# A change to a kernel

A Trainium2 kernel in raw Bass. Each change is traced through the code before it is run; then its result is given, and at the end why.

## The inputs

The reference program's inputs, by name, type and shape:

~~~text
x: float32 [512, 512]
src: int32 [16896]
dst: int32 [16896]
edge_type_2: int32 [16896]
L0_gnn_Wq: float32 [512, 512]
L0_gnn_bq: float32 [512]
L0_gnn_Wk: float32 [512, 512]
L0_gnn_bk: float32 [512]
L0_gnn_Wv: float32 [512, 512]
L0_gnn_bv: float32 [512]
L0_gnn_Wo: float32 [512, 512]
L0_gnn_bo: float32 [512]
L0_gnn_W1: float32 [512, 1024]
L0_gnn_b1: float32 [1024]
L0_gnn_W2: float32 [1024, 512]
L0_gnn_b2: float32 [512]
L0_gnn_g1: float32 [512]
L0_gnn_be1: float32 [512]
L0_gnn_g2: float32 [512]
L0_gnn_be2: float32 [512]
L1_gnn_lin_W: float32 [512, 512]
L1_gnn_lin_b: float32 [512]
L1_gnn_lin_a: float32 [512]
L1_gnn_conv_W1: float32 [2, 512, 512]
L1_gnn_conv_b1: float32 [2, 512]
L1_gnn_conv_a: float32 [2]
L1_gnn_conv_W2: float32 [2, 512, 512]
L1_gnn_conv_b2: float32 [2, 512]
L1_gnn_bn_gamma: float32 [2, 512]
L1_gnn_bn_beta: float32 [2, 512]
L2_gnn_W: float32 [512, 512]
L2_gnn_b: float32 [512]
L3_gnn_basis1: float32 [30, 512, 512]
L3_gnn_att1: float32 [2, 30]
L3_gnn_gate_w1: float32 [2, 512, 1]
L3_gnn_root1: float32 [512, 512]
L3_gnn_bias1: float32 [512]
L3_gnn_basis2: float32 [30, 512, 512]
L3_gnn_att2: float32 [2, 30]
L3_gnn_gate_w2: float32 [2, 512, 1]
L3_gnn_root2: float32 [512, 512]
L3_gnn_bias2: float32 [512]
~~~

## The kernel

This version passes the check below. Parts that the changes do not touch are left out, as marked.

~~~python
from contextlib import ExitStack
import concourse.bass as bass
import numpy as np
from concourse import mybir
F32 = mybir.dt.float32
F32R = mybir.dt.float32r
BF16 = mybir.dt.bfloat16
F16 = mybir.dt.float16
I32 = mybir.dt.int32
ALU = mybir.AluOpType
ACT = mybir.ActivationFunctionType
P = 128
N = 512
D = 512
C = D // P
HEADS = 8
HD = D // HEADS
# ... lines 18 to 33 left out
RELS = 2
KB = C * BASES
Q = RELS * C
COLT = 4
UNITS = P // COLT
BATCH = 4
BATCHES = UNITS // BATCH
# ... lines 41 to 53 stand in the diff
    COLS[_name] = sum(n for _, n in COLS.values()), _n
NCOLS = sum(n for _, n in COLS.values())
def build(nc, x, src, dst, etype, weights, rows, cols, alphas, att, basis, scratch, out):
    with ExitStack() as ctx:
        def sb(name, shape, dt=F32):
            return ctx.enter_context(nc.sbuf_tensor(name, shape, dt))
        names = {}
        def sem(name):
            if name not in names:
                names[name] = ctx.enter_context(nc.semaphore(name))
            return names[name]
        bank = [ctx.enter_context(nc.psum_tensor(f"bank{i}", [P, N], F32)) for i in range(8)]
        def places(first, then):
            with ExitStack() as early:
                a = [early.enter_context(nc.sbuf_tensor(*t)) for t in first]
            return a + [ctx.enter_context(nc.sbuf_tensor(*t)) for t in then]
# ... lines 70 to 77 stand in the diff
            [("vr", [P, C, D], F32), ("adjT", [P, C, N], F32)],
            [("G0_hi", [P, C, D], F32R), ("G0_lo", [P, C, D], F32R)])
        s01, gated0_hi, gated0_lo = places(
            [("s01", [P, 2 * C, D], F32)],
            [("gated0_hi", [P, C, D], F32R), ("gated0_lo", [P, C, D], F32R)])
        s0, s1 = s01[:, 0:C, :], s01[:, C:2 * C, :]
        bring, w_hi, w_lo = places(
            [("bring", [P, BATCH, COLT, D], F32)],
            [("w_hi", [P, 2 * C, D], F32R), ("w_lo", [P, 2 * C, D], F32R)])
# ... lines 87 to 94 stand in the diff
             ("unused", [P, 2 * C * D - C * N // 2 - C * N // 2 - 11 * ECH], F32)],
            [("gated1_hi", [P, C, D], F32R), ("gated1_lo", [P, C, D], F32R)])
        x_hi, x_lo = gated1_hi, gated1_lo
# ... lines 98 to 119 left out
            at = COLS[name][0]
            return colsb[:, at + i:at + i + n]
# ... lines 122 to 135 stand in the diff
            return 2 * C + 2 * c + use - 1 if use in (2, 3) else use * C + c + 1
        def blk(t, c):
            return slice(c * t, (c + 1) * t)
        with nc.Block() as block:
            @block.sync
            def _(sp):
# ... lines 142 to 168 left out
                for c in range(C):
                    sp.wait_ge(sem("rel1_out_sum"), c + 1)
                    sp.dma_start(out[:, c, :], hr[:, c, :]).then_inc(sem("out_stored"), 16)
                sp.wait_ge(sem("out_stored"), 16 * C)
            @block.gpsimd
            def _(pool):
                pool.memset(attw[:, :, :], 0.0).then_inc(sem("att_zero"), 1)
                pool.iota(iota[:, :], [[1, N]], base=0, channel_multiplier=0,
                          allow_small_or_imprecise_dtypes=True).then_inc(sem("iota"), 1)
                pool.memset(zeros[:, :], 0.0).then_inc(sem("zeros"), 1)
                pool.memset(ones[:, :], 1.0).then_inc(sem("ones"), 1)
                pool.memset(ident[:, :], 0.0).then_inc(sem("ident0"), 1)
# ... lines 181 to 196 stand in the diff
                    pool.dma_start(row(name), rows[i, :].partition_broadcast(P)).then_inc(
                        sem(f"row_slot{i % RSLOTS}_loaded"), 16)
                def load_w(layer):
                    for par in range(2):
                        pool.wait_ge(sem(f"w_stored{par}"), (layer + 1) * (BATCHES // 2) * COLT * 16)
# ... lines 202 to 223 stand in the diff
            @block.scalar
            def _(act):
# ... lines 226 to 228 left out
                def relu_norm(use, c, done):
                    root(use, c)
                    act.wait_ge(sem(f"nbias{use}"), c + 1)
                    act.activation(hr[:, c, :], xr[:, c, :], ACT.Relu, scale=st(use, c, 9),
                                   bias=st(use, c, 10)).then_inc(sem(done), 1)
# ... lines 234 to 243 stand in the diff
                        b = u // BATCH
                        act.wait_ge(sem("basis_used"), u + 1)
                        if b >= 2 and u % BATCH == 0:
                            act.wait_ge(sem(f"w_stored{b % 2}"), (b // 2) * COLT * 16)
                        act.copy(stage[:, b % 2, u % BATCH, :], bank[6 + u % 2][:, :]).then_inc(
                            sem("stage_ready"), 1)
                def qk_take(t):
                    which, c = divmod(t, C)
                    if which == 0:
                        act.wait_ge(sem("bq8"), 1)
                        act.wait_ge(sem("q_psum"), c + 1)
                        act.activation(qT[:, c, :], bank[c][:, :], ACT.Identity, scale=HD ** -0.5,
                                       bias=bq8[:, c:c + 1]).then_inc(sem("q"), 1)
                    else:
                        take("k", kT[:, c, :], c, col("bk", c))
                def distances(i):
# ... lines 260 to 262 left out
                    act.activation(distance[:, i % 2, :], iota[:, 0:P], ACT.Abs, scale=-1.0,
                                   bias=dst_lo[:, n:n + 1]).then_inc(sem("distance"), 1)
# ... lines 265 to 297 left out
                for it in range(2 * C):
                    for half in range(2):
                        act.wait_ge(sem("centred"), 2 * it + half + 1)
# ... lines 301 to 306 stand in the diff
                    act.copy(s0[:, c, :], bank[c][:, :]).then_inc(sem("ao"), 1)
                root(1, 0)
                root(1, 1)
                turn("adjT", adjT, 0)
                turn("adjT", adjT, 1)
                root(1, 2)
                turn("adjT", adjT, 2)
# ... lines 314 to 331 stand in the diff
                                   bias=st(4 + l, c, 11)).then_inc(sem(f"bn{l}"), 1)
                def x3_hi(c):
                    act.wait_ge(sem("x3_psum"), c + 1)
# ... lines 335 to 344 stand in the diff
                    root(4 + l, 1)
                    batch_norm(l, 0)
                    take(f"c2_{l}", s1[:, 2, :], 2, col("c2b", l * C + 2))
                    root(4 + l, 2)
                    batch_norm(l, 1)
                    take(f"c2_{l}", s1[:, 3, :], 3, col("c2b", l * C + 3))
                    if l == 0:
                        batch_norm(0, 2)
                        root(4, 3)
                        x3_hi(0)
# ... lines 355 to 366 stand in the diff
                        root(5, 3)
# ... lines 368 to 373 left out
                for c in range(C):
# ... lines 375 to 377 left out
                    act.activation(hr[:, c, :], xr[:, c, :], ACT.Relu, scale=gcn_s[:, c, 3:4],
                                   bias=gcn_s[:, c, 4:5]).then_inc(sem("h_gcn"), 1)
                    act.wait_ge(sem("h_gcn"), c + 1)
                    act.copy(x_hi[:, c, :], hr[:, c, :]).then_inc(sem("h_gcn_hi"), 1)
# ... lines 382 to 388 stand in the diff
                    act.activation(gate[:, layer, c, :], bank[4 + c % 2][:, 0:RELS], ACT.Sigmoid).then_inc(
                        sem("sigmoid"), 1)
                def gated(layer, c):
                    act.wait_ge(sem("sigmoid"), layer * C + c + 1)
                    for rel, g in enumerate((gated0_hi, gated1_hi)):
                        act.activation(g[:, c, :], hr[:, c, :], ACT.Copy,
                                       scale=gate[:, layer, c, rel:rel + 1]).then_inc(sem("gated_hi"), 1)
                def G_hi(layer, rel):
                    for c in range(C):
                        act.wait_ge(sem(f"G{rel}_psum"), layer * C + c + 1)
                        act.copy((G0_hi, G1_hi)[rel][:, c, :], bank[rel * C + c][:, :]).then_inc(sem("G_hi"), 1)
                def split_w(layer, rel):
                    if layer:
                        act.wait_ge(sem("rel_psum"), C)
                    else:
# ... lines 404 to 409 stand in the diff
                                   bias=st(7, c, 10)).then_inc(sem("h_rel0"), 1)
# ... lines 411 to 413 left out
                turn("relT0", hT, 0)
# ... lines 415 to 448 left out
            def _(dve):
                steps = [0]
                def step(ins):
                    steps[0] += 1
                    ins.then_inc(sem("dve_step"), 1)
                    return steps[0]
                def after(n):
                    dve.wait_ge(sem("dve_step"), n)
# ... lines 457 to 496 left out
                    dve.wait_ge(sem("v_psum"), c + 1)
# ... lines 498 to 557 left out
                NH = N // 2
# ... lines 559 to 561 left out
                def take_scores(it, half):
                    half_n, m = divmod(it, C)
                    if it >= 2 and half == 0:
                        dve.wait_ge(sem("pv_used"), it - 1)
                    if it < C:
                        dve.wait_ge(sem("mask"), m + 1)
                    for q in range(2 * half, 2 * half + 2):
                        h0 = 4 * (q // 2) + q % 2
                        dve.wait_ge(sem("scores_psum"), it * 4 + q + 1)
                        dve.tensor_tensor(scores_of(it)[:, h0:h0 + 3:2, :],
# ... lines 572 to 577 stand in the diff
                for it in range(2 * C):
                    sc = scores_of(it)
                    dve.wait_ge(sem("scores"), 4 * it + 4)
                    if it:
                        dve.wait_ge(sem("probs"), it)
# ... lines 583 to 601 left out
                def affine_norm(use, t, c, g, be, dest, done):
                    dve.wait_ge(sem("var_inverse"), norms(use, c))
# ... lines 604 to 609 stand in the diff
                dve.wait_ge(sem("ident"), 1)
                for c in range(C):
                    after(step(dve.tensor_tensor(qT[:, c, :], cnt[:, 0, c, :], cnt[:, 1, c, :], ALU.add)))
                    dve.tensor_tensor(qT[:, c, blk(P, c)], qT[:, c, blk(P, c)], ident[:, :],
                                      ALU.add).then_inc(sem("adj"), 1)
# ... lines 615 to 621 left out
                for c in range(C):
                    dve.wait_ge(sem("o_psum"), c + 1)
                    dve.wait_ge(sem("h_plus_bo"), c + 1)
                    after(step(dve.tensor_tensor(vr[:, c, :], bank[c][:, :], hr[:, c, :], ALU.add)))
# ... lines 626 to 631 stand in the diff
                for c in range(C):
                    dve.wait_ge(sem("h0"), c + 1)
                    dve.tensor_tensor(xr[:, c, :], xr[:, c, :], row("be2"), ALU.add).then_inc(sem("x_plus"), 1)
                dve.wait_ge(sem("adjT"), C)
                for c in range(C):
                    dve.tensor_copy(adjT_r[:, c, :], adjT[:, c, :]).then_inc(sem("adjT_r"), 1)
                def split(x, c, done):
# ... lines 639 to 645 stand in the diff
                    norm_stats(2, hr[:, c, :], c)
                    dve.wait_ge(sem("x_plus"), c + 1)
                    affine_norm(2, hr[:, c, :], c, "g2", xr[:, c, :], xr[:, c, :], "x1")
                    dve.wait_ge(sem("x1"), c + 1)
                    norm_stats(3, xr[:, c, :], c)
# ... lines 651 to 657 stand in the diff
                                                        ALU.min, ALU.mult)))
# ... lines 659 to 664 stand in the diff
                                                 ALU.mult)))
                    after(step(dve.tensor_scalar(st(4 + l, c, 11), st(4 + l, c, 6), st(4 + l, c, 10), -1.0,
                                                 ALU.mult, ALU.mult)))
                    dve.tensor_scalar(st(4 + l, c, 11), st(4 + l, c, 11), col("bet", l * C + c), None,
                                      ALU.add).then_inc(sem(f"bnb{l}"), 1)
                def x3_lo(c):
                    dve.wait_ge(sem("x3_hi"), c + 1)
                    dve.tensor_tensor(x_lo[:, :, blk(P, c)], bank[4 + c % 2][:, :].rearrange("p (f n) -> p f n", f=C),
                                      x_hi[:, :, blk(P, c)].bitcast(F32), ALU.subtract).then_inc(sem("x3"), 1)
                for l in range(2):
                    for c in range(C):
# ... lines 676 to 683 stand in the diff
                            norm_stats(4 + l, s1[:, c, :], c)
                        if l == 0 and c == C:
                            x3_lo(0)
# ... lines 687 to 694 stand in the diff
                        dve.tensor_tensor(xr[:, c, :], xr[:, c, :], bank[4 + c % 2][:, :], ALU.add).then_inc(
# ... lines 696 to 698 left out
                    if 1 <= c <= C:
                        dve.wait_ge(sem("dinv"), 1)
                        dve.wait_ge(sem("rstd"), norms(6, c - 1))
                        scale, bias = gcn_s[:, c - 1, 3:4], gcn_s[:, c - 1, 4:5]
                        after(step(dve.tensor_scalar(scale, st(6, c - 1, 9), gcn_s[:, c - 1, 2:3], None, ALU.mult)))
                        dve.tensor_scalar(bias, st(6, c - 1, 6), scale, -1.0, ALU.mult, ALU.mult).then_inc(
                            sem("gcn_nb"), 1)
                    if c >= 2:
                        dve.wait_ge(sem("h_gcn_hi"), c - 1)
# ... lines 708 to 713 stand in the diff
                                                        ALU.mult, ALU.add)))
                    after(step(dve.scalar_tensor_tensor(s1[:, c, :], s0[:, c, :], 0.01, s0[:, c, :], ALU.mult,
                                                        ALU.max)))
                    dve.wait_ge(sem("h_gcn"), c + 1)
                    dve.tensor_tensor(xr[:, c, :], xr[:, c, :], s1[:, c, :], ALU.add).then_inc(sem("x6"), 1)
# ... lines 719 to 725 left out
                def gated_lo(layer, c):
                    for rel, (hi, lo) in enumerate(((gated0_hi, gated0_lo), (gated1_hi, gated1_lo))):
                        dve.wait_ge(sem("gated_hi"), (layer * C + c) * RELS + rel + 1)
                        dve.scalar_tensor_tensor(lo[:, c, :], hr[:, c, :], gate[:, layer, c, rel:rel + 1],
                                                 hi[:, c, :].bitcast(F32), ALU.mult, ALU.subtract).then_inc(
                                                     sem(f"gated{rel}"), 1)
                def G_lo(layer, rel):
                    hi, lo = ((G0_hi, G0_lo), (G1_hi, G1_lo))[rel]
                    for c in range(C):
                        dve.wait_ge(sem("G_hi"), (layer * RELS + rel) * C + c + 1)
                        dve.tensor_tensor(lo[:, c, :], bank[rel * C + c][:, :], hi[:, c, :].bitcast(F32),
                                          ALU.subtract).then_inc(sem(f"G{rel}"), 1)
                def split_w(layer, rel):
                    dve.wait_ge(sem("w_hi"), layer * RELS + rel + 1)
                    dve.tensor_tensor(w_lo[:, blk(C, rel), :], qkw[:, blk(C, rel), :],
                                      w_hi[:, blk(C, rel), :].bitcast(F32), ALU.subtract).then_inc(
# ... lines 742 to 748 stand in the diff
                G_lo(0, 0)
                split_w(0, 1)
                for c in range(C):
                    dve.wait_ge(sem("h_rel0"), c + 1)
                    dve.tensor_tensor(xr[:, c, :], xr[:, c, :], row("bias2"), ALU.add).then_inc(
# ... lines 754 to 759 left out
                    after(step(dve.tensor_tensor(hr[:, c, :], bank[c][:, :], row("bias1"), ALU.add)))
# ... lines 761 to 776 left out
            def _(pe):
                def turn(src, c, ready, done, free=None):
                    pe.wait_ge(sem(ready), c + 1)
                    if c >= 2:
                        pe.wait_ge(sem(done), c - 1)
                    elif free:
                        pe.wait_ge(sem(free), C)
                    for f in range(C):
                        mm = pe.transpose(bank[4 + c % 2][:, blk(P, f)], src[:, c, blk(P, f)], ident[:, :])
                    mm.then_inc(sem(done + "_psum"), 1)
                unit = iter(range(2 * UNITS))
                def units(n):
                    for u in (next(unit) for _ in range(n)):
# ... lines 790 to 796 left out
                        for j in range(COLT):
                            mm = pe.matmul(bank[6 + u % 2][32 * j:32 * j + 32, :], attw[0:KB, u // UNITS, :],
# ... lines 799 to 801 left out
                IN_PAIRS = [(c, k) for k in range(C) for c in (0, 1)] + [(c, k) for c in (2, 3) for k in range(C)]
                BY_TILE = [(c, k) for c in range(C) for k in range(C)]
                ALL_BANKS = [(c, k) for k in range(C) for c in range(C)]
                def products(lhs, rhs, ready, done, order=IN_PAIRS, kn=C, cs=range(C), t0=0):
                    seen = 0
                    for c, k in order:
                        if c not in cs:
                            continue
                        need = max(k, c) + 1
                        if ready and need > seen:
                            pe.wait_ge(sem(ready), need + t0)
                            seen = need
# ... lines 814 to 827 stand in the diff
                        for c, k in order:
                            if c not in cs:
                                continue
                            need = (k if order is ALL_BANKS else max(k, c)) + 1
                            if ready and need > seen:
                                seen = need
                                pe.wait_ge(sem(ready), seen)
                            for i, x in enumerate((x_hi, x_lo)):
                                mm = pe.matmul(bank[c][:, :], x[:, k, blk(P, c)].bitcast(dt), counts[:, k, :],
# ... lines 837 to 901 left out
                NH = N // 2
# ... lines 903 to 918 left out
                for it in range(2 * C):
# ... lines 920 to 926 left out
                    pe.wait_ge(sem("probs"), it + 1)
                    for h in range(HEADS):
                        at = HD * (h % 2)
                        mm = pe.matmul(bank[h // 2][at:at + HD, blk(NH, half_n)], vr[:, m, blk(HD, h)],
                                       sc[:, h, :], start=(m == 0), stop=(m == C - 1), skip_group_check=True)
                    mm.then_inc(sem("pv_used"), 1)
                stage_row("o", s0, "ao", "o_psum")
                for c in range(C):
                    turn(qT, c, "adj", "adjT")
                units(2)
# ... lines 937 to 962 stand in the diff
                turn(hr, 2, "h2", "hT2")
                lin_tile(2)
                turn(hr, 3, "h2", "hT2")
# ... lines 966 to 973 stand in the diff
                turn(s1, 0, "bn0", "x3", "hT2")
                turn(s1, 1, "bn0", "x3", "hT2")
                units(2)
                aggregate_column(0)
                turn(s1, 2, "bn0", "x3")
                aggregate_column(1)
                turn(s1, 3, "bn0", "x3")
# ... lines 981 to 988 stand in the diff
                for c in range(C):
                    if c >= 2:
                        pe.wait_ge(sem("x5"), c - 1)
                    for f in range(C):
                        mm = pe.transpose(bank[4 + c % 2][:, blk(P, f)], s1[:, f, blk(P, c)], ident[:, :])
                    mm.then_inc(sem("x4_psum"), 1)
                    if c == 1:
                        units(2)
# ... lines 997 to 1003 stand in the diff
                        mm = pe.matmul(bank[4 + c % 2][:, 0:RELS], hT[:, k, blk(P, c)],
                                       col(f"gw{layer + 1}", k * RELS, RELS), start=(k == 0), stop=(k == C - 1))
                    mm.then_inc(sem("gates_psum"), 1)
                def G(layer, rel, ks):
                    parts = ((gated0_hi, gated0_lo), (gated1_hi, gated1_lo))[rel]
                    def rounds(dt, counts):
                        for k in ks:
                            pe.wait_ge(sem(f"gated{rel}"), layer * C + k + 1)
                            for f in range(C):
                                if k == 0 and layer and not rel:
# ... lines 1014 to 1028 stand in the diff
                    for k in range(C):
                        pe.matmul(bank[c][:, :], hT[:, k, blk(P, c)], w[:, k, :], start=(k == 0), stop=False)
# ... lines 1031 to 1033 left out
                    for rel, (g_hi, g_lo) in enumerate(((G0_hi, G0_lo), (G1_hi, G1_lo))):
                        for k in range(C):
                            for a, b in ((g_hi, w_hi), (g_hi, w_lo), (g_lo, w_hi)):
                                mm = pe.matmul(bank[c][:, :], a[:, k, blk(P, c)], b[:, rel * C + k, :],
# ... lines 1038 to 1082 left out
    weights = np.stack([_chunked(w) for w in (
        i["L0_gnn_Wq"], i["L0_gnn_Wk"], i["L0_gnn_Wv"], i["L0_gnn_Wo"], w1[:, :D], w1[:, D:], w2[:D], w2[D:],
        i["L1_gnn_lin_W"].T, conv1[0].T, conv2[0].T, conv1[1].T, conv2[1].T,
        i["L2_gnn_W"], i["L3_gnn_root1"], i["L3_gnn_root2"])])
# ... lines 1087 to 1110 left out
~~~

## The check

Each version is built for the chip and then run in the instruction-level simulator with its race detector on. The run must end, and the outputs must be finite and agree with the reference within bounds. A version can fail by a data race, a semaphore race, a deadlock, NaN or inf, wrong values, a read of memory that it has not written, or a refusal by the build. The simulator fills memory that was never written with NaN and refuses most reads of bytes that still belong to an earlier tile.

## Change 1, to the kernel above

~~~diff
--- before.py
+++ after.py
@@ -41,13 +41,20 @@
 EARLY_UNITS = 8
 WEIGHTS = ("q", "k", "v", "o", "f1a", "f1b", "f2a", "f2b", "lin",
            "c1_0", "c2_0", "c1_1", "c2_1", "gcn", "root1", "root2")
-WSLOTS = 4
-LAST_READ = {"q": ("q_psum", C), "k": ("k_psum", C), "v": ("v_psum", C), "o": ("o_psum", C),
-             "f1a": ("ff1_psum", C), "f1b": ("ff1_psum", 2 * C), "f2a": ("ff2_psum", C),
-             "f2b": ("ff2_psum", C), "lin": ("lin_psum", C), "c1_0": ("c1_0_psum", C),
-             "c2_0": ("c2_0_psum", C), "c1_1": ("c1_1_psum", C)}
+PLACE = {"q": 0, "k": 1, "v": 2, "o": 3, "f1a": "hT", "f1b": "hT", "f2a": "hT", "f2b": 0, "lin": 1,
+         "c1_0": "hT", "c2_0": "hT", "c1_1": "hT", "c2_1": "hT", "gcn": "hT", "root1": 2, "root2": 3}
+PARTS = {"f1a": (0, "k_psum", C), "f1b": (1, "o_psum", C), "lin": (1, "ff1_psum", 2 * C),
+         "c1_0": (0, "ff2_psum", C), "c2_0": (1, "lin_psum", C), "c1_1": (0, "c1_0_psum", C),
+         "c2_1": (1, "c2_0_psum", C), "gcn": (0, "c1_1_psum", C)}
+IN_PARTS = tuple(PARTS)
+LAST_READ = {"f1a": ("v_psum", C), "f1b": ("weight_parts", C), "f2a": ("weight_parts", 2 * C),
+             "f2b": ("ff1_psum", C), "lin": ("ff1_psum", C), "c1_0": ("ff2_psum", C),
+             "c2_0": ("weight_parts", 4 * C), "c1_1": ("weight_parts", 5 * C),
+             "c2_1": ("weight_parts", 6 * C), "gcn": ("weight_parts", 7 * C),
+             "root1": ("c2_1_psum", C), "root2": ("c2_1_psum", C)}
+T_ORDER = ("h1T", "hT2", "agg0", "agg1", "agg2")
 ROWS = ("bv", "bo", "g1", "be1", "b2", "g2", "be2", "lin_b", "lin_a", "gcn_b", "bias1", "bias2")
-RSLOTS = 6
+RSLOTS = 5
 COLS = {}
 for _name, _n in (("bq", C), ("bk", C), ("b1", 2 * C), ("c1b", 2 * C), ("c2b", 2 * C), ("gam", 2 * C),
                   ("bet", 2 * C), ("gw1", RELS * C), ("gw2", RELS * C)):
@@ -70,8 +77,9 @@
         xr = sb("xr", [P, C, D])
         hr = sb("hr", [P, C, D])
         hT = sb("hT", [P, C, D])
-        qkw, _, adjT_r = places(
-            [("qkw", [P, 2 * C, D], F32)], [("adj_part", [P, C, N], F32), ("adjT_r", [P, C, N], F32R)])
+        qkw, hT_hi, hT_lo = places(
+            [("qkw", [P, 2 * C, D], F32)], [("hT_hi", [P, C, D], F32R), ("hT_lo", [P, C, D], F32R)])
+        adjT_r = sb("adjT_r", [P, C, N], F32R)
         qT, kT = qkw[:, 0:C, :], qkw[:, C:2 * C, :]
         cnt = sb("cnt", [P, 2, C, N])
         vr, adjT, G0_hi, G0_lo = places(
@@ -87,8 +95,11 @@
         stage, G1_hi, G1_lo = places(
             [("stage", [P, 2, BATCH, D], F32)],
             [("G1_hi", [P, C, D], F32R), ("G1_lo", [P, C, D], F32R)])
-        wring01, cnt_r = places([("wring01", [P, 2, C, D], F32)], [("cnt_r", [P, 2, C, N], F32R)])
-        wring23 = sb("wring23", [P, 2, C, D])
+        wring01, w0_hi, w0_lo = places(
+            [("wring01", [P, 2, C, D], F32)], [("w0_hi", [P, C, D], F32R), ("w0_lo", [P, C, D], F32R)])
+        wring23, w1_hi, w1_lo = places(
+            [("wring23", [P, 2, C, D], F32)], [("w1_hi", [P, C, D], F32R), ("w1_lo", [P, C, D], F32R)])
+        cnt_r = (w0_hi, w0_lo)
         softmax_tmp, mask, edge_i, dst_part, edge_f, edge_w, _, gated1_hi, gated1_lo = places(
             [("softmax_tmp", [P, C, N // 2], F32), ("mask", [P, C, N], BF16), ("edge_i", [P, 3, ECH], I32),
              ("dst_part", [P, 2, ECH], I32), ("edge_f", [P, 5, ECH], F32), ("edge_w", [P, ECH], I32),
@@ -122,14 +133,16 @@
         def row(name):
             return rring[:, ROWS.index(name) % RSLOTS, :]
         def weight(name):
-            slot = WEIGHTS.index(name) % WSLOTS
-            return (wring01 if slot < 2 else wring23)[:, slot % 2, :, :]
+            slot = PLACE[name]
+            return hT[:, :, :] if slot == "hT" else (wring01, wring23)[slot // 2][:, slot % 2, :, :]
+        def weight_parts(name):
+            return ((w0_hi, w0_lo), (w1_hi, w1_lo))[PARTS[name][0]]
         def need_row(eng, name):
             i = ROWS.index(name)
             eng.wait_ge(sem(f"row_slot{i % RSLOTS}_loaded"), 16 * (i // RSLOTS + 1))
         def need_weight(eng, name):
-            i = WEIGHTS.index(name)
-            eng.wait_ge(sem(f"weight_slot{i % WSLOTS}_loaded"), 16 * (i // WSLOTS + 1))
+            place = [w for w in WEIGHTS if PLACE[w] == PLACE[name]]
+            eng.wait_ge(sem(f"weight_{PLACE[name]}_loaded"), 16 * (place.index(name) + 1))
         def st(use, c, a, b=None):
             return stat[:, use, c, a:(a + 1 if b is None else b)]
         def norms(use, c):
@@ -181,16 +194,16 @@
                 pool.wait_ge(sem("ident0"), 1)
                 pool.affine_select(out=ident[:, :], in_=ident[:, :], compare_op=ALU.not_equal, fill=1.0,
                                    base=0, pattern=[[-1, P]], channel_multiplier=1).then_inc(sem("ident"), 1)
-                for i in range(WSLOTS):
-                    pool.dma_start(weight(WEIGHTS[i]), weights[i]).then_inc(sem(f"weight_slot{i}_loaded"), 16)
+                for i in range(4):
+                    pool.dma_start(weight(WEIGHTS[i]), weights[i]).then_inc(sem(f"weight_{i}_loaded"), 16)
                 for i in range(RSLOTS):
                     pool.dma_start(row(ROWS[i]), rows[i, :].partition_broadcast(P)).then_inc(
                         sem(f"row_slot{i}_loaded"), 16)
                 def load_weight(name):
                     i = WEIGHTS.index(name)
-                    last, tiles = LAST_READ[WEIGHTS[i - WSLOTS]]
+                    last, tiles = LAST_READ[name]
                     pool.wait_ge(sem(last), tiles)
-                    pool.dma_start(weight(name), weights[i]).then_inc(sem(f"weight_slot{i % WSLOTS}_loaded"), 16)
+                    pool.dma_start(weight(name), weights[i]).then_inc(sem(f"weight_{PLACE[name]}_loaded"), 16)
                 def load_row(name, last):
                     i = ROWS.index(name)
                     pool.wait_ge(sem(last), C)
@@ -202,22 +215,21 @@
                     if layer:
                         pool.wait_ge(sem("w_lo"), RELS)
                     else:
-                        pool.wait_ge(sem("agg2_psum"), C)
+                        pool.wait_ge(sem("gcn_psum"), C)
                     pool.dma_start(qkw[:, :, :], scratch[layer]).then_inc(sem("w_loaded"), 16)
-                for n in ("f1a", "f1b", "f2a"):
+                load_row("g2", "v")
+                load_weight("f1a")
+                load_row("be2", "h_plus_bo")
+                load_weight("f1b")
+                load_row("lin_b", "h1")
+                load_row("lin_a", "h1")
+                load_weight("f2a")
+                load_row("gcn_b", "h1_plus_b2")
+                for n in ("f2b", "lin", "c1_0"):
                     load_weight(n)
-                load_row("be2", "v")
-                load_row("lin_b", "h_plus_bo")
-                load_weight("f2b")
-                load_row("lin_a", "h1")
-                load_row("gcn_b", "h1")
-                load_row("bias1", "h1_plus_b2")
-                load_weight("lin")
-                load_weight("c1_0")
-                load_weight("c2_0")
-                load_weight("c1_1")
-                load_row("bias2", "x1")
-                for n in ("c2_1", "gcn", "root1", "root2"):
+                load_row("bias1", "x1")
+                load_row("bias2", "x_plus")
+                for n in ("c2_0", "c1_1", "c2_1", "gcn", "root1", "root2"):
                     load_weight(n)
                 load_w(0)
                 load_w(1)
@@ -234,10 +246,20 @@
                 def turn(done, dest, c):
                     act.wait_ge(sem(done + "_psum"), c + 1)
                     act.copy(dest[:, :, blk(P, c)],
-                             bank[4 + c % 2][:, :].rearrange("p (f n) -> p f n", f=C)).then_inc(sem(done), 1)
+                             bank[4 + c % 2][:, :].rearrange("p (f n) -> p f n", f=C)).then_inc(
+                                 sem("T_hi" if done in T_ORDER else done), 1)
+                def split_weight(name):
+                    need_weight(act, name)
+                    act.wait_ge(sem(PARTS[name][1]), PARTS[name][2])
+                    if name == "c1_0":
+                        act.wait_ge(sem("weight_parts"), 3 * C)
+                    for k in range(C):
+                        act.copy(weight_parts(name)[0][:, k, :], weight(name)[:, k, :]).then_inc(
+                            sem("weight_hi"), 1)
                 def take(done, dest, c, bias=0.0, func=ACT.Identity, b=None):
                     act.wait_ge(sem(done + "_psum"), c + 1)
-                    act.activation(dest, bank[c % C][:, :], func, bias=bias).then_inc(sem(b or done), 1)
+                    act.activation(dest, bank[c % C][:, :], func, bias=bias).then_inc(
+                        sem("T_hi" if done in T_ORDER else b or done), 1)
                 unit = iter(range(2 * UNITS))
                 def stage_units(n):
                     for u in (next(unit) for _ in range(n)):
@@ -301,6 +323,8 @@
                         sc = s01[:, (it % 2) * C + 2 * half:(it % 2) * C + 2 * half + 2, :]
                         act.activation(sc, sc, ACT.Exp).then_inc(sem("exped"), 1)
                     stage_units(BATCH)
+                    if it == 0:
+                        split_weight("f1a")
                 stage_units(2)
                 act.wait_ge(sem("pv_used"), 2 * C)
                 for c in range(C):
@@ -314,18 +338,21 @@
                 turn("adjT", adjT, 3)
                 root(1, 3)
                 stage_units(2)
-                for c in range(C):
-                    turn("h1T", hT, c)
+                split_weight("f1b")
+                for c in range(C):
+                    turn("h1T", hT_hi, c)
                 for t in range(2 * C):
                     take("ff1", s01[:, t, :], t, col("b1", t), ACT.Relu)
-                for c in range(C):
+                split_weight("lin")
+                for c in range(C):
+                    if c == C - 1:
+                        turn("hT2", hT_hi, 0)
+                        turn("hT2", hT_hi, 1)
                     root(2, c)
-                    if c == C - 1:
-                        turn("hT2", hT, 0)
-                        turn("hT2", hT, 1)
                     relu_norm(3, c, "h2")
-                turn("hT2", hT, 2)
-                turn("hT2", hT, 3)
+                split_weight("c1_0")
+                turn("hT2", hT_hi, 2)
+                turn("hT2", hT_hi, 3)
                 def batch_norm(l, c):
                     act.wait_ge(sem(f"bnb{l}"), c + 1)
                     act.activation(s1[:, c, :], s1[:, c, :], ACT.Relu, scale=st(4 + l, c, 10),
@@ -335,10 +362,12 @@
                     act.copy(x_hi[:, :, blk(P, c)],
                              bank[4 + c % 2][:, :].rearrange("p (f n) -> p f n", f=C)).then_inc(sem("x3_hi"), 1)
                 for c in range(C):
-                    take("agg0", hT[:, c, :], c)
+                    take("agg0", hT_hi[:, c, :], c)
+                split_weight("c2_0")
                 for l in range(2):
                     for c in range(C):
                         take(f"c1_{l}", s0[:, c, :], c, col("c1b", l * C + c), b=f"c1_{l}_sum")
+                    split_weight("gcn" if l else "c1_1")
                     take(f"c2_{l}", s1[:, 0, :], 0, col("c2b", l * C))
                     take(f"c2_{l}", s1[:, 1, :], 1, col("c2b", l * C + 1))
                     root(4 + l, 0)
@@ -355,12 +384,13 @@
                         x3_hi(1)
                         batch_norm(0, 3)
                         stage_units(2)
-                        take("agg1", hT[:, 0, :], 0)
+                        take("agg1", hT_hi[:, 0, :], 0)
                         x3_hi(2)
-                        take("agg1", hT[:, 1, :], 1)
+                        take("agg1", hT_hi[:, 1, :], 1)
                         x3_hi(3)
-                        take("agg1", hT[:, 2, :], 2)
-                        take("agg1", hT[:, 3, :], 3)
+                        take("agg1", hT_hi[:, 2, :], 2)
+                        take("agg1", hT_hi[:, 3, :], 3)
+                        split_weight("c2_1")
                         stage_units(2)
                     else:
                         batch_norm(1, 2)
@@ -382,7 +412,7 @@
                     if c == 0:
                         stage_units(2)
                 for c in range(C):
-                    take("agg2", hT[:, c, :], c)
+                    take("agg2", hT_hi[:, c, :], c)
                 stage_units(2)
                 def gates(layer, c):
                     act.wait_ge(sem("gates_psum"), layer * C + c + 1)
@@ -404,6 +434,7 @@
                         act.wait_ge(sem("basis_used"), 2 * UNITS)
                     act.wait_ge(sem("w_loaded"), 16 * (layer + 1))
                     act.copy(w_hi[:, blk(C, rel), :], qkw[:, blk(C, rel), :]).then_inc(sem("w_hi"), 1)
+                act.wait_ge(sem("weight_parts"), len(IN_PARTS) * C)
                 def relu7(c):
                     act.wait_ge(sem("nbias7"), c + 1)
                     act.activation(hr[:, c, :], xr[:, c, :], ACT.Relu, scale=st(7, c, 9),
@@ -572,6 +603,22 @@
                                           bank[4 + q % 2][:, :].rearrange("p (a n) -> p a n", a=2),
                                           mask[:, m, blk(NH, half_n)].unsqueeze(1).to_broadcast([P, 2, NH]),
                                           ALU.mult).then_inc(sem("scores"), 1)
+                def split_weight(name):
+                    hi, lo = weight_parts(name)
+                    i = IN_PARTS.index(name)
+                    for k in range(C):
+                        dve.wait_ge(sem("weight_hi"), i * C + k + 1)
+                        dve.tensor_tensor(lo[:, k, :], weight(name)[:, k, :], hi[:, k, :].bitcast(F32),
+                                          ALU.subtract).then_inc(sem("weight_parts"), 1)
+                def T_lo(done, c):
+                    dve.wait_ge(sem("T_hi"), T_ORDER.index(done) * C + c + 1)
+                    if done in ("h1T", "hT2"):
+                        dve.tensor_tensor(hT_lo[:, :, blk(P, c)],
+                                          bank[4 + c % 2][:, :].rearrange("p (f n) -> p f n", f=C),
+                                          hT_hi[:, :, blk(P, c)].bitcast(F32), ALU.subtract).then_inc(sem(done), 1)
+                    else:
+                        dve.tensor_tensor(hT_lo[:, c, :], bank[c][:, :], hT_hi[:, c, :].bitcast(F32),
+                                          ALU.subtract).then_inc(sem(done), 1)
                 take_scores(0, 0)
                 take_scores(0, 1)
                 need_row(dve, "bo")
@@ -604,6 +651,7 @@
                     after(step(dve.scalar_tensor_tensor(t, t, st(use, c, 6), row(g), ALU.subtract, ALU.mult)))
                     dve.wait_ge(sem("rstd"), norms(use, c))
                     dve.scalar_tensor_tensor(dest, t, st(use, c, 9), be, ALU.mult, ALU.add).then_inc(sem(done), 1)
+                split_weight("f1a")
                 for c in range(C):
                     dve.wait_ge(sem("hT0_psum"), c + 1)
                     dve.tensor_tensor(hr[:, c, :], hr[:, c, :], row("bo"), ALU.add).then_inc(sem("h_plus_bo"), 1)
@@ -626,6 +674,9 @@
                     norm_stats(1, vr[:, c, :], c)
                     affine_norm(1, vr[:, c, :], c, "g1", row("be1"), vr[:, c, :], "h1")
                 for c in range(C):
+                    T_lo("h1T", c)
+                split_weight("f1b")
+                for c in range(C):
                     dve.wait_ge(sem("h1T_psum"), c + 1)
                     dve.tensor_tensor(vr[:, c, :], vr[:, c, :], row("b2"), ALU.add).then_inc(sem("h1_plus_b2"), 1)
                 need_row(dve, "be2")
@@ -639,7 +690,11 @@
                     after(step(dve.tensor_copy(x_hi[:, c, :], x[:, c, :])))
                     dve.tensor_tensor(x_lo[:, c, :], x[:, c, :], x_hi[:, c, :].bitcast(F32),
                                       ALU.subtract).then_inc(sem(done), 1)
-                for c in range(C):
+                split_weight("lin")
+                for c in range(C):
+                    if c == C - 1:
+                        T_lo("hT2", 0)
+                        T_lo("hT2", 1)
                     dve.wait_ge(sem("ff2_psum"), c + 1)
                     dve.wait_ge(sem("h1_plus_b2"), c + 1)
                     after(step(dve.tensor_tensor(hr[:, c, :], bank[c][:, :], vr[:, c, :], ALU.add)))
@@ -651,7 +706,11 @@
                     nbias(3, c)
                 need_row(dve, "lin_b")
                 need_row(dve, "lin_a")
-                for c in range(C):
+                T_lo("hT2", 2)
+                T_lo("hT2", 3)
+                for c in range(C):
+                    if c == 1:
+                        split_weight("c1_0")
                     dve.wait_ge(sem("lin_psum"), c + 1)
                     after(step(dve.tensor_tensor(s1[:, c, :], bank[c][:, :], row("lin_b"), ALU.add)))
                     after(step(dve.scalar_tensor_tensor(s0[:, c, :], s1[:, c, :], 0.0, row("lin_a"),
@@ -659,6 +718,9 @@
                     after(step(dve.scalar_tensor_tensor(vr[:, c, :], s1[:, c, :], 0.0, s0[:, c, :], ALU.max,
                                                         ALU.add)))
                     split(vr, c, "x2")
+                for c in range(C):
+                    T_lo("agg0", c)
+                split_weight("c2_0")
                 def batch_scale(l, c):
                     dve.wait_ge(sem("rstd"), norms(4 + l, c))
                     after(step(dve.tensor_scalar(st(4 + l, c, 10), st(4 + l, c, 9), col("gam", l * C + c), None,
@@ -676,8 +738,10 @@
                         dve.wait_ge(sem(f"c1_{l}_sum"), c + 1)
                         after(step(dve.tensor_scalar(vr[:, c, :], s0[:, c, :], 0.0, alph[:, l:l + 1], ALU.min,
                                                      ALU.mult)))
-                        dve.scalar_tensor_tensor(s0[:, c, :], s0[:, c, :], 0.0, vr[:, c, :], ALU.max,
-                                                 ALU.add).then_inc(sem(f"c1_{l}"), 1)
+                        after(step(dve.scalar_tensor_tensor(vr[:, c, :], s0[:, c, :], 0.0, vr[:, c, :], ALU.max,
+                                                            ALU.add)))
+                        split(vr, c, f"c1_{l}")
+                    split_weight("gcn" if l else "c1_1")
                     for c in range(C + 1):
                         if c < C:
                             dve.wait_ge(sem(f"c2_{l}"), c + 1)
@@ -687,8 +751,13 @@
                         if c:
                             batch_scale(l, c - 1)
                     if l == 0:
+                        x3_lo(1)
+                        x3_lo(2)
+                        T_lo("agg1", 0)
+                        x3_lo(3)
                         for c in range(1, C):
-                            x3_lo(c)
+                            T_lo("agg1", c)
+                        split_weight("c2_1")
                 for c in range(C + 2):
                     if c < C:
                         dve.wait_ge(sem("x4_psum"), c + 1)
@@ -708,6 +777,8 @@
                         dve.tensor_tensor(x_lo[:, c - 2, :], hr[:, c - 2, :], x_hi[:, c - 2, :].bitcast(F32),
                                           ALU.subtract).then_inc(sem("h_gcn_parts"), 1)
                 need_row(dve, "gcn_b")
+                for c in range(C):
+                    T_lo("agg2", c)
                 for c in range(C):
                     dve.wait_ge(sem("gcn_psum"), c + 1)
                     after(step(dve.scalar_tensor_tensor(s0[:, c, :], bank[c][:, :], gcn_s[:, c, 2:3], row("gcn_b"),
@@ -742,7 +813,7 @@
                                           sem("w_lo"), 1)
                 dve.wait_ge(sem("gcn_psum"), C)
                 for rel in range(RELS):
-                    dve.tensor_copy(cnt_r[:, rel, :, :], cnt[:, rel, :, :]).then_inc(sem("cnt_r"), 1)
+                    dve.tensor_copy(cnt_r[rel][:, :, :], cnt[:, rel, :, :]).then_inc(sem("cnt_r"), 1)
                 for c in range(C):
                     gated_lo(0, c)
                 split_w(0, 0)
@@ -814,14 +885,30 @@
                         mm = pe.matmul(bank[c][:, :], lhs(k, c), rhs(k, c), start=(k == 0), stop=(k == kn - 1))
                         if k == kn - 1:
                             mm.then_inc(sem(done), 1)
-                def stage_T(wname, rhs, ready, done, **kw):
-                    need_weight(pe, wname)
-                    w = weight(wname)
-                    products(lambda k, c: w[:, k, blk(P, c)], lambda k, c: rhs[:, k, :], ready, done, **kw)
+                def parts_tile(a, b, c, k, kc, t_major):
+                    for i, j in ((0, 0), (0, 1), (1, 0)):
+                        lhs, rhs = (b[j], a[i]) if t_major else (a[i], b[j])
+                        mm = pe.matmul(bank[c][:, :], lhs[:, k, blk(P, kc)], rhs[:, k, :],
+                                       start=(k == 0 and i == j), stop=(k == C - 1 and i == 1))
+                    return mm
+                def need_parts(wname):
+                    pe.wait_ge(sem("weight_parts"), (IN_PARTS.index(wname) + 1) * C)
+                def parts_stage(wname, x, ready, done, order=None, t_major=True):
+                    need_parts(wname)
+                    seen = 0
+                    for c, k in order or IN_PAIRS:
+                        need = max(k, c) + 1
+                        if ready and need > seen:
+                            pe.wait_ge(sem(ready), need)
+                            seen = need
+                        mm = parts_tile(x, weight_parts(wname), c, k, c, t_major)
+                        if k == C - 1:
+                            mm.then_inc(sem(done), 1)
                 def stage_row(wname, lhs, ready, done, **kw):
                     need_weight(pe, wname)
                     w = weight(wname)
                     products(lambda k, c: lhs[:, k, blk(P, c)], lambda k, c: w[:, k, :], ready, done, **kw)
+                hT_parts, x_parts = (hT_hi, hT_lo), (x_hi, x_lo)
                 def aggregate(ready, done, order=IN_PAIRS, cs=range(C)):
                     def both(dt, counts):
                         seen = 0
@@ -937,26 +1024,26 @@
                 for c in range(C):
                     turn(vr, c, "h1", "h1T", "adjT")
                 pe.wait_ge(sem("h1T"), C)
-                stage_T("f1a", hT, None, "ff1_psum", order=BY_TILE)
-                stage_T("f1b", hT, "ff1", "ff1_psum", order=BY_TILE)
+                parts_stage("f1a", hT_parts, None, "ff1_psum", order=BY_TILE)
+                parts_stage("f1b", hT_parts, "ff1", "ff1_psum", order=BY_TILE)
                 need_weight(pe, "f2a")
                 need_weight(pe, "f2b")
                 w_a, w_b = weight("f2a"), weight("f2b")
                 for c in range(C):
+                    if c == C - 1:
+                        turn(hr, 0, "h2", "hT2", "h1T")
+                        turn(hr, 1, "h2", "hT2", "h1T")
                     for k in range(2 * C):
                         pe.wait_ge(sem("ff1"), max(k + 1, C + c + 1))
                         mm = pe.matmul(bank[c][:, :], s01[:, k, blk(P, c)], (w_a if k < C else w_b)[:, k % C, :],
                                        start=(k == 0), stop=(k == 2 * C - 1))
                     mm.then_inc(sem("ff2_psum"), 1)
-                turn(hr, 0, "h2", "hT2", "h1T")
-                turn(hr, 1, "h2", "hT2", "h1T")
-                need_weight(pe, "lin")
+                need_parts("lin")
                 def lin_tile(c):
                     pe.wait_ge(sem("hT2"), c + 1)
                     pe.wait_ge(sem("x1"), c + 1)
                     for k in range(C):
-                        mm = pe.matmul(bank[c][:, :], hT[:, k, blk(P, c)], weight("lin")[:, k, :],
-                                       start=(k == 0), stop=(k == C - 1))
+                        mm = parts_tile(hT_parts, weight_parts("lin"), c, k, c, False)
                     mm.then_inc(sem("lin_psum"), 1)
                 lin_tile(0)
                 lin_tile(1)
@@ -966,8 +1053,8 @@
                 lin_tile(3)
                 pe.wait_ge(sem("adjT_r"), C)
                 aggregate("x2", "agg0_psum")
-                stage_T("c1_0", hT, "agg0", "c1_0_psum")
-                stage_T("c2_0", s0, "c1_0", "c2_0_psum")
+                parts_stage("c1_0", hT_parts, "agg0", "c1_0_psum")
+                parts_stage("c2_0", x_parts, "c1_0", "c2_0_psum")
                 def aggregate_column(c):
                     pe.wait_ge(sem("x3"), c + 1)
                     aggregate(None, "agg1_psum", order=BY_TILE, cs=(c,))
@@ -981,8 +1068,8 @@
                 aggregate_column(2)
                 aggregate_column(3)
                 units(2)
-                stage_T("c1_1", hT, "agg1", "c1_1_psum")
-                stage_T("c2_1", s0, "c1_1", "c2_1_psum")
+                parts_stage("c1_1", hT_parts, "agg1", "c1_1_psum")
+                parts_stage("c2_1", x_parts, "c1_1", "c2_1_psum")
                 units(4)
                 pe.wait_ge(sem("bn1"), C)
                 pe.wait_ge(sem("x3"), C)
@@ -997,7 +1084,7 @@
                 units(2)
                 aggregate("h_gcn_parts", "agg2_psum", order=ALL_BANKS)
                 units(2)
-                stage_row("gcn", hT, "agg2", "gcn_psum")
+                parts_stage("gcn", hT_parts, "agg2", "gcn_psum", t_major=False)
                 def gates(layer, c):
                     pe.wait_ge(sem(f"relT{layer}"), c + 1)
                     for k in range(C):
@@ -1014,15 +1101,15 @@
                                     pe.wait_ge(sem("rel0_out"), f + 1)
                                 for i, g in enumerate(parts):
                                     mm = pe.matmul(bank[rel * C + f][:, :], g[:, k, blk(P, f)].bitcast(dt),
-                                                   counts[:, rel, k, :], start=(k == 0 and i == 0),
+                                                   counts[:, k, :], start=(k == 0 and i == 0),
                                                    stop=(k == C - 1 and i == 1))
                                 if k == C - 1:
                                     mm.then_inc(sem(f"G{rel}_psum"), 1)
                     with pe.If(fits < 1):
-                        rounds(F32, cnt)
+                        rounds(F32, cnt[:, rel, :, :])
                     with pe.Else():
                         pe.wait_ge(sem("cnt_r"), RELS)
-                        rounds(F32R, cnt_r)
+                        rounds(F32R, cnt_r[rel])
                 def rel_tile(layer, c):
                     w = weight(f"root{layer + 1}")
                     pe.wait_ge(sem("G0"), layer * C + c + 1)
~~~

### Trace

1. What the diff alters, in its order.
- Constants: the four-slot weight ring becomes `PLACE` (0–3 and "hT"), with `PARTS`, `LAST_READ` and `T_ORDER`. `RSLOTS` goes from 6 to 5.
- Buffers: `hT_hi`/`hT_lo` over qkw, `adjT_r` on its own, `w0_*` over wring01, `w1_*` over wring23, `cnt_r = (w0_hi, w0_lo)`.
- Helpers and Pool: new semaphore names, new load order, `load_w(0)` waits on gcn_psum.
- Scalar: `split_weight`, and T_hi increments in `turn`/`take`.
- Vector: `split_weight`, `T_lo`, and `split(vr, c, "c1_l")` in place of writing s0.
- Tensor: `parts_tile`/`parts_stage`, hT2 turns 0 and 1 before ff2 tile 3, per-relation `cnt_r`.

2. Space. `adjT_r` adds C\*N\*4 = 8192 bytes per partition and one row slot gives back 2048, so growth is 6144. Printed buffers: xr, hr, hT, adjT_r 32768; qkw, cnt, vr/adjT, s01 65536; bring 32768; stage, two wrings and the softmax group 65536; rows 10240. The sum is 206848. Iota and the small tensors come on top, in left-out lines 98–119. Against about 208 KiB (212992), the usable figure the Trainium skill's SBUF page gives, this is close. The total cannot be formed, so no refusal follows from it.

3. Do the new views cover the right bytes? Each wring is 2\*4\*512\*4 = 16384 bytes and each part 8192. So w0_hi is place 0, w0_lo place 1, w1_hi place 2, w1_lo place 3. hT_hi is qT and hT_lo is kT.

4. Order on hT. Pool loads f1a, f1b, f2a, c1_0, c2_0, c1_1, c2_1, gcn, which is WEIGHTS order, so `need_weight` values 16 to 128 match.
- f1a waits v_psum 4, the last reader of old hT.
- f1b waits weight_parts 4, f2a 8. Vector's subtract follows Scalar's copy through weight_hi, so both raw reads are over.
- c1_0 waits ff2_psum 4, when f2a has been read.
- c2_0, c1_1, c2_1, gcn wait 16, 20, 24, 28. `IN_PARTS` has indices 0–7 in exactly the order of the Scalar and Vector calls.
Each DMA is issued only after a consumer met the previous count, so two never share the semaphore in flight.

5. Are part bytes free at each write?
- f1a into w0 waits k_psum 4; q came before k only if Tensor issued it so, and `qk_take` counts q first.
- f1b into w1 waits o_psum 4.
- f2b (place 0) and lin (place 1) load after ff1_psum 4, when f1a's products are done.
- lin into w1 waits ff1_psum 8.
- c1_0 into w0 covers raw f2b and raw lin. ff2_psum closes the first; `act.wait_ge(sem("weight_parts"), 3 * C)` closes the second.
- c2_0, c1_1, c2_1, gcn wait lin, c1_0, c2_0, c1_1 psum respectively, the previous user of that pair.
- root1/root2 wait c2_1_psum. cnt_r is written after `dve.wait_ge(sem("gcn_psum"), C)`.

6. hT_hi/hT_lo over qkw. The h1T copies come after Scalar met adjT_psum 4 (qT read) and pv_used 8 (kT read, scores preceding pv). `load_w(0)` now waits gcn_psum, the last reader. Raw gcn in hT is over before relT0 by `act.wait_ge(sem("weight_parts"), len(IN_PARTS) * C)`.

7. T_hi counts. Scalar emits h1T 1–4, hT2 5–8, agg0 9–12, agg1 13–16, agg2 17–20. Vector waits index\*4+c+1: hT2 tile 2 waits 7, agg1 tile 0 waits 13. Scalar alone increments, so no mixing. The old names h1T, hT2, agg* are now raised by Vector after its own PSUM read, so a turn's wait on `done` frees bank 4/5 from both readers.

8. Does the moved hT2 turn close a cycle? Tensor at c=3 waits h2 ≥ 1, then 2. Scalar gives those in its trips 0 and 1, from ff2 tiles 0 and 1. Scalar trip 3 turns 0 and 1 before `root(2, 3)`; Vector trip 3 runs `T_lo` 0 and 1 before ff2_psum 4. All three agree. f1b's reads of hT_hi precede the transpose on Tensor, whose matmuls complete in program order.

9. First splits. Scalar's f1a after `it == 0` needs f1a loaded, which needs v and v_psum; Vector's v code stands before its scores. Tensor's order there is left out. Vector's f1a split follows the score loop; Scalar does not wait for it inside its own score loop, and f1b's load also sits behind h_plus_bo, issued right after that split. No cycle.

10. Middle. Pool passes h1, weight_parts 8, h1_plus_b2, then f2b, lin. Vector gives h1_plus_b2 after splitting f1b; Scalar waits for lin only after ff1. c1_0's Vector split sits at lin trip 1, after T_lo 2 and 3; Scalar's copy comes before turns 2 and 3 and needs only ff2 and lin parts. It runs.

11. agg1. Scalar: x3_hi 0, 1, agg1 0, x3_hi 2, agg1 1, x3_hi 3, agg1 2, 3. Vector: x3_lo 0, 1, 2, T_lo 0, x3_lo 3, T_lo 1–3. Tensor's turn 2 wants x3 ≥ 1, turn 3 x3 ≥ 2, column 3 x3 4. Every wait points backwards.

12. Values. `parts_tile` issues hi·hi, hi·lo, lo·hi; start is set at k=0, (0,0) alone, stop at k=3, (1,0). Bank c is written after need ≥ c+1, so its reader is done. Swapping operands by `t_major` reproduces the old layouts; gcn keeps activation as lhs. For c1, `after(step(...))` separates the vr update from `split`; x_hi/x_lo were read by agg0 or agg1 before c1_l_psum, and x3_hi follows c2_0 through x3_psum.

13. Rows with five slots. g2 replaces bv after v, be2 bo after h_plus_bo, lin_b g1 and lin_a be1 after h1, gcn_b b2 after h1_plus_b2, bias1 g2 after x1, bias2 be2 after x_plus. Each wait but the one on v is the old row's last printed use; bv's use is in a left-out line. The `need_row` for g2 is in a left-out line.

14. Operands. fp32r copies on Scalar and subtractions with a PSUM input on Vector have one PSUM input each, legal. `counts[:, k, :]` fits both `cnt[:, rel, :, :]` and `cnt_r[rel]`. The removed `stage_T` has no printed caller left; the q/k stages are unprinted.

15. Weighing. No printed line breaks an order or a count. The riskiest access is c1_0's parts over raw lin, closed by the extra `3 * C` wait. The residual doubt is the unprinted space total. The forecast is a pass.

Verdict before the run: it passes the check (chance of passing: 77 in 100).

### Result

The version passed the check.

## Why change 1 passed

A near version deadlocked:

~~~text
DeadlockException: Deadlock detected!
simulate(): machine quiescent with 12 timeline(s) still parked — deadlock:
  Core 0: DVE waits for ACT, ACT waits for DVE.
  The program has branches, so an instruction said to be still to come may never run.
  Core 0: DVE is stuck at I-2271 (TensorTensor, kernel.py:616): T_hi (Sem170) is 4 and must be >= 5. ACT I-1002 (TensorCopy, kernel.py:248) would add 1, but comes 1 instruction after I-1000, where ACT is stuck; 15 more instructions would add to it.
[cut]
~~~

From that version to this one:

~~~diff
--- before.py
+++ after.py
@@ -346,8 +346,8 @@
                 split_weight("lin")
                 for c in range(C):
-                    root(2, c)
                     if c == C - 1:
                         turn("hT2", hT_hi, 0)
                         turn("hT2", hT_hi, 1)
+                    root(2, c)
                     relu_norm(3, c, "h2")
                 split_weight("c1_0")
~~~

Three engines (Tensor, Scalar and Vector) exchange work in the last trip of the ff2 loop. Vector runs `T_lo("hT2", 0)` and `T_lo("hT2", 1)` before it takes ff2 tile 3 and computes the use-2 statistics of that tile. `T_lo` waits `T_ORDER.index(done) * C + c + 1`, here 1·4+0+1 = 5, and only Scalar raises `T_hi`, for hT2 in `turn`. So Scalar must run both `turn("hT2", ...)` calls before `root(2, c)` at c = 3, as the passing version does. Those turns need only h2 tiles 0 and 1, from Scalar's trips 0 and 1. Tensor likewise transposes them before ff2 tile 3.

The near version put `root(2, c)` first. DVE stuck with T_hi at 4 and 5 required fits exactly: the four h1T copies were counted, and hT2's first copy, ACT I-1002, still lay behind I-1000. I-1000 is likely in `root(2, 3)`, whose body is left out. It would need statistics that Vector computes only after `T_lo`, which closes the cycle.

The rule comes from code and message: each engine stops at its first unmet wait, so two engines' queues must order a mutual exchange compatibly. The old kernel also had `root(2, c)` first, safely: Vector had no `T_lo`, so its statistics did not wait for Scalar's turn.

The trace in hindsight. Step 8 decided it: Scalar's trip 3 "turns 0 and 1 before `root(2, 3)`", while Vector's trip runs `T_lo` first. That is the order the near version lacked.

Step 12 is false in "Bank c is written after need ≥ c+1": f1a passes `None` as `ready`, so that wait is skipped, and `pe.wait_ge(sem("h1T"), C)` covers its banks instead.

The pass settles the space doubt of step 2 for this build. Step 5 (q before k), step 9 (Tensor's early order), step 13 (`need_row` for g2) and step 14 (the q and k stages) leaned on left-out lines; the simulator found no fault there. No chip run is shown.

To carry over. When a copy on one engine gains a second half on another, and both engines also exchange other work in the same loop trip, list the two queues side by side and check that each wait's increment stands ahead of anything that needs the waiter's later output.
